# A change to a kernel

A Trainium2 kernel in raw Bass. Each change is traced through the code before it is run; then its result is given, and at the end why.

## The inputs

The reference program's inputs, by name, type and shape:

~~~text
L0_attn_x: float32 [2, 1024, 128]
L0_attn_Wq: float32 [128, 128]
L0_attn_bq: float32 [128]
L0_attn_Wk: float32 [128, 128]
L0_attn_bk: float32 [128]
L0_attn_Wv: float32 [128, 128]
L0_attn_bv: float32 [128]
L0_attn_Wo: float32 [128, 128]
L0_attn_bo: float32 [128]
L0_attn_attn_scale: float32 [1]
L0_ffn_gate_weight: float32 [32, 128]
L0_ffn_e_score_correction_bias: float32 [32]
L0_ffn_experts_gate_up: float32 [32, 128, 128]
L0_ffn_experts_down: float32 [32, 128, 64]
L0_ffn_shared_gate_w: float32 [128, 128]
L0_ffn_shared_up_w: float32 [128, 128]
L0_ffn_shared_down_w: float32 [128, 128]
~~~

## The kernel

This version passes the check below. Parts that the changes do not touch are left out, as marked.

~~~python
import concourse.bass as bass
from concourse import mybir
from concourse.alu_op_type import AluOpType as ALU
from contextlib import ExitStack
P = 128
B, T, C = 2, 1024, 128
HEADS, D = 16, 8
CHUNK = 64
E, I, TOP_K = 32, 64, 6
N_GROUP, TOPK_GROUP = 8, 4
ROUTE_SCALE = 2.5
EPS = 1e-5
BANK = 512
NTOK = B * T
NT = NTOK // P
NC = NTOK // BANK
KT = T // P
HG = 4
GPB = HEADS // HG
NG = B * GPB
STRIP = P // HG
NS = 3
NPAIR = E // 2
WIDE_G = N_GROUP + 8 - TOPK_GROUP
WIDE_E = E + 8 - TOP_K
NU = NPAIR + 1
ROWS_QK = 48
MROW = 96
K_MAX = 72
K_EXP = MROW + 3
ONES = float.fromhex("0x1.007f000000000p+0")
def max_units():
    units = []
    for qt in range(KT - 1, -1, -1):
        n = T - P * qt
        for part, (k0, m) in enumerate([(P * qt, min(n, BANK)), (P * qt + BANK, n - BANK)]):
            if m <= 0:
                continue
            per = BANK // m if BANK % m == 0 else 1
            for j in range(0, HG, per):
                units.append(([(j + a, qt, k0, m, a * m) for a in range(per)], m, part))
    return units
# ... lines 43 to 54 left out
MAXU, EXPU = max_units(), exp_units()
NM = len(MAXU) + 1
NE = len(EXPU)
EXPS_UP_TO = {kt: sum(u[0] >= kt for u in EXPU) for kt in range(KT)}
PIECE = 256
PIECES = [(kt, c0) for kt in range(KT - 1, -1, -1) for c0 in range(0, P * (kt + 1), PIECE)]
NV = len(PIECES)
PIECES_UP_TO = {kt: sum(p[0] >= kt for p in PIECES) for kt in range(KT)}
UPPER_DONE = PIECES_UP_TO[KT // 2]
QUAD = 4
TAIL = ([("out", 0, t) for t in range(QUAD)] + [("turn", 0, 0), ("proj", 0, 0)]
        + [("out", 1, t) for t in range(QUAD)] + [("turn", 1, 0), ("x1T", 0, 0), ("proj", 1, 0), ("logit", 0, 0),
                                                  ("x1T", 1, 0), ("logit", 1, 0), ("comb", 1, 0)])
TAIL_AT = dict(zip([*range(14), 18, 20, 31], range(len(TAIL))))
NORM_AT = (7, 14)
ROUTER_AT = 22
LAST = -3e38
def attention_order():
    ev, mm, vv = ([(g, n) for g in range(NG) for n in range(k)] for k in (NE, NM, NV))
    hop, rows_latency, load = 240, 4500, 6000
    LEAD = 1.5
# ... lines 76 to 78 left out
    act_todo, pe_order, act_order, masks_before = [], [], [], []
# ... lines 80 to 83 left out
    def run_act(until):
        nonlocal act
        while act_todo:
            what, g, n, ready, cost = min(act_todo, key=lambda a: max(a[3], act))
            start = max(ready, act)
            if start > until:
                return
            act_todo.remove((what, g, n, ready, cost))
            act = start + cost
            act_order.append((what, g, n))
            {"x": x_done, "c": copied, "t": {}}[what][g, n] = act + hop
    def ready_e():
        k = i["e"]
        g, n = ev[k]
        kt = EXPU[n][0]
        out = max(m_done.get((g, NM - 1), 1e18) + rows_latency, x_done.get(ev[k - 2], 1e18) if k >= 2 else 0)
        order = KT * g + KT - 1 - kt
        if order >= 2:
            pg, pk = (order - 2) // KT, KT - 1 - (order - 2) % KT
            out = max(out, v_done.get((pg, PIECES_UP_TO[pk] - 1), 1e18) - 300)
        return out
# ... lines 105 to 115 left out
    def ready_v():
        g, n = vv[i["v"]]
        kt, c0 = PIECES[n]
        out = x_done.get((g, EXPS_UP_TO[kt] - 1), 1e18) + (1200 if n + 1 == PIECES_UP_TO[kt] else 0)
        if kt == KT - 1:
            out = max(out, copied.get((g - 1, c0 // BANK), 1e18))
        return out
    def ready_t():
        return tail_ready if i["m"] == len(mm) else 1e18
    while any(i[k] < len(s) for k, s in streams.items()):
# ... lines 126 to 151 left out
        elif k == "t":
            kind, q, _ = TAIL[i[k]]
            if kind == "x1T":
                masks_before.append(sum(x_done.get((g, EXPS_UP_TO[kt] - 1), 1e18) <= t - 1500
                                        for g in range(NG) for kt in range(KT)))
            t += {"proj": 900, "logit": 400, "comb": 500}.get(kind, 250)
            tail_ready = t + lag[kind]
            if kind == "proj":
                x1_ready = t + 3500
            if i[k] + 1 < len(TAIL) and TAIL[i[k] + 1][0] == "x1T":
                tail_ready = max(tail_ready, x1_ready)
            if i[k] + 1 < len(TAIL) and TAIL[i[k] + 1][0] == "comb":
                tail_ready = t + 24000
            if kind in ("turn", "x1T", "logit", "comb"):
                act_todo.append(("t", 0, i[k], t + hop, 500))
# ... lines 167 to 179 left out
def build(nc, a, out):
    f32, bf16, f32r = mybir.dt.float32, mybir.dt.bfloat16, mybir.dt.float32r
    u32 = mybir.dt.uint32
    ACT, AX = mybir.ActivationFunctionType, mybir.AxisListType
    ctx = ExitStack()
    with ctx:
        def sb(name, shape, dt):
            return ctx.enter_context(nc.sbuf_tensor(name, shape, dt))
        def sem(name):
            return ctx.enter_context(nc.semaphore(name))
        ident = sb("ident", [P, P], f32)
        identb = sb("identb", [P, P], bf16)
# ... lines 192 to 202 left out
        rows_q = sb("rows_q", [P, NS, HG * T], bf16)
        rows_k = sb("rows_k", [P, NS, HG * T], bf16)
# ... lines 205 to 211 left out
        ve, half, rstd = (sb(n, [P, NT], f32) for n in ("ve", "half", "rstd"))
        csum, cs2 = sb("csum", [P, KT], f32), sb("cs2", [P, KT], f32)
        with ExitStack() as early:
            def first(name, shape, dt):
                return early.enter_context(nc.sbuf_tensor(name, shape, dt))
# ... lines 217 to 222 left out
        sg, au, hh, moT = (sb(n, [P, 2, BANK], f32) for n in ("sg", "au", "hh", "moT"))
        hhi, hlo = (sb(n, [P, 2, BANK], f32r) for n in ("hhi", "hlo"))
        yy = sb("yy", [P, 2, QUAD, C], f32)
# ... lines 226 to 229 left out
        at = [0]
        def piece_of(n):
            at[0] += n
            return work[:, at[0] - n:at[0]]
        sc, sfc, comb, ex = (piece_of(KT * E) for _ in range(4))
        cres = piece_of(KT * E)
        gs, g_rest = (piece_of(KT * WIDE_G).rearrange("p (t g) -> p t g", g=WIDE_G) for _ in range(2))
        msk, rest = (piece_of(KT * WIDE_E).rearrange("p (t e) -> p t e", e=WIDE_E) for _ in range(2))
        keep = piece_of(KT * N_GROUP).rearrange("p (t g) -> p t g", g=N_GROUP)
        g8, m8 = (piece_of(KT * 8).rearrange("p (t k) -> p t k", k=8) for _ in range(2))
        cpart = rows_k[:, NS - 1, 0:KT * 3 * E].rearrange("p (t h e) -> p t h e", h=3, e=E)
        combT = rows_q[0:3 * E, NS - 1, 0:NTOK]
        sel = rows_q[0:3 * E, NS - 1, NTOK:NTOK + NPAIR * P]
        ps = ctx.enter_context(nc.psum_tensor("ps", [P, 8 * BANK], f32))
        def bank(n, cols=BANK, at=0):
            return ps[:, n * BANK + at:n * BANK + at + cols]
        s_wq = sem("s_wq")
        s_w = sem("s_w")
        s_xt = [sem(f"s_xt{n}") for n in range(NC)]
        s_c = sem("s_c")
        s_c2 = sem("s_c2")
        s_mw = sem("s_mw")
        s_gw = [sem("s_gw0"), sem("s_gw1")]
        s_bqs = sem("s_bqs")
        s_pj = sem("s_pj")
# ... lines 255 to 269 left out
        s_st = sem("s_st")
        s_ex = sem("s_ex")
# ... lines 272 to 274 left out
        s_gs = sem("s_gs")
        s_t1, s_rc, s_at, s_t2, s_aT, s_wo = (sem(n) for n in ("s_t1", "s_rc", "s_at", "s_t2", "s_aT", "s_wo"))
        s_r, s_bn, s_mv, s_ve, s_rs, s_hf, s_x1 = (sem(n) for n in ("s_r", "s_bn", "s_mv", "s_ve", "s_rs", "s_hf", "s_x1"))
        s_t3, s_hi, s_lo, s_lg, s_sig, s_rt, s_cp, s_ct, s_cT = (
            sem(n) for n in ("s_t3", "s_hi", "s_lo", "s_lg", "s_sig", "s_rt", "s_cp", "s_ct", "s_cT"))
        s_g, s_u, s_cb, s_sg, s_au, s_hh, s_hhi, s_hlo, s_dn, s_mo, s_t4, s_y4 = (
            sem(n) for n in ("s_g", "s_u", "s_cb", "s_sg", "s_au", "s_hh", "s_hhi", "s_hlo", "s_dn", "s_mo", "s_t4", "s_y4"))
        s_y, s_xb, s_gl, s_mk, s_lk = sem("s_y"), sem("s_xb"), sem("s_gl"), sem("s_mk"), sem("s_lk")
        s_out = [sem("s_out0"), sem("s_out1")]
        s_tc = [sem("s_tc6"), sem("s_tc7")]
        scr = a["scratch"]
        def pairs(i):
            return i - i // NU
        def wait_read(eng, i):
            if i % NU < NPAIR:
                eng.wait_ge(s_au, pairs(i + 1))
            else:
                eng.wait_ge(s_hh, i + 1)
        TOP = 6 + NM % 2
        FIRST_BANKS = (6, 7, 0, 1)
        def max_bank(g, n):
            return FIRST_BANKS[n % len(FIRST_BANKS)] if g == 0 else 6 + n % 2
        ACC, BACK = 6, 7
        BACK_AT = {33: 0, 38: 1, 55: 2}
        SUM_AT = {at + 2: n for at, n in BACK_AT.items()}
        ROOT_AT = {NORM_AT[0] + 1: (2, 2 * QUAD), NORM_AT[1] + 1: (3, 3 * QUAD),
                   **{at + 2: (4 + n, QUAD * n) for at, n in SUM_AT.items()}, NC * NU: (7, 3 * QUAD)}
        def tail_bank(b, k):
            which = k % 2 if b == 0 else 1
            return s_tc[which], bank(6 + which)
        def tail_count(b, k):
            return k // 2 + 1 if b == 0 else len(TAIL) // 2 + k + 1
        def wait_step(eng, b, k):
            eng.wait_ge(tail_bank(b, k)[0], tail_count(b, k))
        pe_order, act_order, masks_before, _ = attention_order()
        block = ctx.enter_context(nc.Block())
        @block.sync
        def _(sp):
            def load_chunk(n):
                sp.dma_start(xT[:, n * BANK:(n + 1) * BANK], a["xT"][:, n * BANK:(n + 1) * BANK]).then_inc(s_xt[n], 16)
# ... lines 315 to 357 left out
            sp.dma_start(gate_w[:, :], a["gateT"]).then_inc(s_c2, 16)
            sp.dma_start(ebias[:, :], a["ebias"].to_broadcast([P, E])).then_inc(s_c2, 16)
            def load_unit(u):
                if u >= 2:
                    sp.wait_ge(s_gs, 2 * (u - 1))
                sp.dma_start(w_raw[:, u % 2, :], a["unitT"][:, u, :]).then_inc(s_gw[u % 2], 16)
            def store_max(g):
                s = g % NS
                sp.wait_ge(s_mh, g + 1)
                for h in range(3):
                    sp.dma_start(rows_q[MROW + h:MROW + h + 1, s, :], mh[:, h, :]).then_inc(s_mrow[s], 16)
            u = 0
            for g in range(NG):
                store_max(g)
                if 1 <= g <= NG - NS:
                    sp.wait_ge(s_st, NE * g)
                    load_rows(g + NS - 1)
                for _ in range(3):
                    if u < NU:
                        load_unit(u)
                        u += 1
                if g == NG - 2:
                    sp.wait_ge(s_st, NE * (NG - 2))
                    sp.dma_start(sel, a["sel"]).then_inc(s_mw, 16)
            for n in range(NC):
                sp.wait_ge(s_y, QUAD * (n + 1))
                sp.dma_start(out[n * BANK:(n + 1) * BANK, :].rearrange("(t p) c -> p t c", p=P),
                             yy[:, n % 2, :, :]).then_inc(s_out[n % 2], 16)
            for s in range(2):
                sp.wait_ge(s_out[s], 16 * NC // 2)
        @block.gpsimd
        def _(pool):
            for s in range(1, NS):
                pool.memset(rows_q[0:MROW, s, :].bitcast(f32), 0.0).then_inc(s_zero, 1)
                pool.memset(rows_k[0:MROW, s, :].bitcast(f32), 0.0).then_inc(s_zero, 1)
                pool.wait_ge(s_zero, 3 * s - 1)
                pool.memset(rows_k[MROW:P, s, :].bitcast(f32), ONES).then_inc(s_zero, 1)
                pool.wait_ge(s_zero, 3 * s)
            pool.memset(half[:, :], -0.5).then_inc(s_hf, 1)
# ... lines 397 to 400 left out
            def values(g):
                pool.wait_ge(s_v, 2 * (g // GPB + 1))
                if g >= 2:
                    pool.wait_ge(s_pv, NV * (g - 1))
                c0 = (g % GPB) * STRIP
                src = V[:, (g // GPB) * KT:(g // GPB + 1) * KT, c0:c0 + STRIP]
                pool.tensor_copy(Vg[:, g % 2, :, :, 0:D],
                                 src.rearrange("p k (j d) -> p k j d", d=D)).then_inc(s_vg, 1)
                pool.wait_ge(s_vg, g + 1)
# ... lines 410 to 421 left out
            def split_unit(u):
                pool.wait_ge(s_gw[u % 2], 16 * (u // 2 + 1))
                pool.tensor_copy(w_hi[:, u, :], w_raw[:, u % 2, :]).then_inc(s_gs, 1)
                pool.wait_ge(s_gs, 2 * u + 1)
                pool.tensor_tensor(w_lo[:, u, :], w_raw[:, u % 2, :], w_hi[:, u, :], ALU.subtract).then_inc(s_gs, 1)
                pool.wait_ge(s_gs, 2 * u + 2)
            def root(n, at, k):
                pool.wait_ge(s_ve, n + 1)
                pool.tensor_tensor(rstd[:, at:at + k], ve[:, at:at + k], half[:, at:at + k], ALU.pow).then_inc(s_rs, 1)
                pool.wait_ge(s_rs, n + 1)
# ... lines 432 to 448 left out
            def low_part(i):
                pool.wait_ge(s_hhi, i + 1)
                if i >= 2:
                    pool.wait_ge(s_dn, i - 1)
                pool.tensor_tensor(hlo[:, i % 2, :], hh[:, i % 2, :], hhi[:, i % 2, :], ALU.subtract).then_inc(s_hlo, 1)
# ... lines 454 to 460 left out
        def _(act):
# ... lines 462 to 471 left out
            def exponentials(g, n):
                kt, j, per, stride = EXPU[n]
                cols = P * (kt + 1)
                act.wait_ge(s_st, NE * g + n + 1)
                if KT * g + KT - 1 - kt >= 2:
                    pg, pk = (g, kt + 2) if kt + 2 < KT else (g - 1, kt + 2 - KT)
                    act.wait_ge(s_pv, NV * pg + PIECES_UP_TO[pk])
                src = ps[:, (n % 2) * 2 * BANK:(n % 2 + 1) * 2 * BANK]
                if per > 1:
                    src = src[:, 0:per * stride].rearrange("p (j n) -> p j n", j=per)[:, :, 0:cols]
                    dst = probs[:, (KT - 1 - kt) % 2, :].rearrange("p (j n) -> p j n", j=HG)[:, j:j + per, 0:cols]
                else:
                    src = src[:, 0:cols]
                    dst = probs[:, (KT - 1 - kt) % 2, j * T:j * T + cols]
                act.activation(dst, src, ACT.Exp).then_inc(s_ex, 1)
            def copy_output(g, h):
                act.wait_ge(s_pv, NV * g + (UPPER_DONE if h else NV))
                act.copy(oT[:, g, h * BANK:(h + 1) * BANK], bank(4 + h)).then_inc(s_ea[h], 1)
            def tail_step(b, k):
                kind, q, _ = TAIL[k]
                n, (o, src) = 2 * b + q, tail_bank(b, k)
                if kind == "turn":
                    act.wait_ge(s_t2, n + 1)
                    act.copy(attT[:, :], src).then_inc(o, 1)
                elif kind == "x1T":
                    act.wait_ge(s_t3, n + 1)
                    if n == 0:
                        act.wait_ge(s_vg, NG)
                    act.copy(x1hi[:, n * BANK:(n + 1) * BANK], src).then_inc(s_hi, 1)
                elif kind == "logit":
                    act.wait_ge(s_lg, n + 1)
                    if n == 2:
                        act.wait_ge(s_cp, 1)
                    act.activation(ex[:, q * QUAD * E:(q + 1) * QUAD * E], src[:, 0:QUAD * E], ACT.Exp,
                                   scale=-1.0).then_inc(o, 1)
                elif kind == "comb":
                    act.wait_ge(s_ct, b + 1)
                    act.copy(combT[:, b * T:(b + 1) * T], src[0:3 * E, :].bitcast(bf16)).then_inc(s_cT, 1)
            for kind, g, n in act_order:
                if kind == "x":
                    exponentials(g, n)
# ... lines 513 to 516 left out
            def expert_sum(n):
                act.wait_ge(s_dn, NU * (n + 1))
                if n >= 2:
                    act.wait_ge(s_t4, n - 1)
                act.copy(moT[:, n % 2, :], bank(ACC)).then_inc(s_mo, 1)
            def high_part(i):
                act.wait_ge(s_hh, i + 1)
                if i >= 2:
                    act.wait_ge(s_dn, i - 1)
                act.copy(hhi[:, i % 2, :], hh[:, i % 2, :]).then_inc(s_hhi, 1)
# ... lines 527 to 540 left out
        def _(dve):
# ... lines 542 to 587 left out
            def link(*steps):
                if count[0]:
                    dve.wait_ge(s_lk, count[0])
                for step in steps:
                    step().then_inc(s_lk, 1)
                count[0] += len(steps)
# ... lines 594 to 607 left out
            def residual(b, k):
                n, (done, src) = 2 * b + TAIL[k][1], tail_bank(b, k)
                dve.wait_ge(s_wo, n + 1)
                quad = x[:, QUAD * n:QUAD * (n + 1), :]
                dve.tensor_tensor(quad, src.rearrange("p (t c) -> p t c", c=C), quad, ALU.add).then_inc(done, 1)
            def statistics(b, k):
                n, (done, _) = 2 * b + TAIL[k][1], tail_bank(b, k)
                dve.wait_ge(done, tail_count(b, k))
                for t in range(QUAD * n, QUAD * (n + 1)):
                    dve.bn_stats(stats[:, t, :], x[:, t, :]).then_inc(s_bn, 1)
            def aggregate(n, before):
                dve.wait_ge(s_bn, before + QUAD)
                for t in range(QUAD * n, QUAD * (n + 1)):
                    dve.bn_aggr(mv[:, t, :], stats[:, t, :]).then_inc(s_mv, 1)
                dve.wait_ge(s_mv, before + QUAD)
                quad = slice(QUAD * n, QUAD * (n + 1))
                dve.tensor_scalar(ve[:, quad], mv[:, quad, 1], EPS, None, ALU.add).then_inc(s_ve, 1)
            def first_norm(n, before):
                dve.wait_ge(s_rs, before + 1)
                for t in range(QUAD * n, QUAD * (n + 1)):
                    dve.tensor_scalar(x[:, t, :], x[:, t, :], mv[:, t, 0:1], rstd[:, t:t + 1],
                                      ALU.subtract, ALU.mult).then_inc(s_x1, 1)
            def x1_low(b, k):
                n, (done, src) = 2 * b + TAIL[k][1], tail_bank(b, k)
                dve.wait_ge(s_hi, n + 1)
                cols = slice(n * BANK, (n + 1) * BANK)
                dve.tensor_tensor(x1lo[:, cols], src, x1hi[:, cols], ALU.subtract).then_inc(done, 1)
            sc3, sfc3, comb3, cres3 = (v.rearrange("p (t e) -> p t e", e=E) for v in (sc, sfc, comb, cres))
            per = E // N_GROUP
            by_token = [P, KT, E]
            def router(b, n):
                if n == 0:
                    for q in range(2):
                        k = TAIL.index(("logit", q, 0))
                        dve.wait_ge(tail_bank(b, k)[0], tail_count(b, k))
                    link(lambda: dve.tensor_scalar(ex, ex, 1.0, None, ALU.add))
                    link(lambda: dve.reciprocal(sc, ex))
                    if b == 0:
                        link(lambda: dve.memset(gs[:, :, N_GROUP:], LAST))
                        link(lambda: dve.memset(msk[:, :, E:], LAST))
                elif n == 1:
                    link(lambda: dve.tensor_tensor(sfc3, sc3, ebias[:, :].unsqueeze(1).to_broadcast(by_token), ALU.add))
                    link(lambda: dve.tensor_reduce(gs[:, :, 0:N_GROUP], sfc.rearrange("p (t g e) -> p t g e", e=per, g=N_GROUP),
                                                   AX.X, ALU.max))
                elif n == 2:
                    link(*(lambda t=t: dve.max(g8[:, t, :], gs[:, t, 0:N_GROUP]) for t in range(KT)))
                elif n == 3:
                    link(lambda: dve.memset(g8[:, :, TOPK_GROUP:], LAST))
                    link(*(lambda t=t: dve.match_replace(g_rest[:, t, :], g8[:, t, :], gs[:, t, :], LAST) for t in range(KT)))
                elif n == 4:
                    link(lambda: dve.tensor_tensor(keep, gs[:, :, 0:N_GROUP], g_rest[:, :, 0:N_GROUP], ALU.not_equal))
                    link(lambda: dve.tensor_tensor(
                        msk[:, :, 0:E].rearrange("p t (g e) -> p t g e", e=per),
                        sfc.rearrange("p (t g e) -> p t g e", e=per, g=N_GROUP),
                        keep.unsqueeze(3).to_broadcast([P, KT, N_GROUP, per]), ALU.mult))
                elif n == 5:
                    link(*(lambda t=t: dve.max(m8[:, t, :], msk[:, t, 0:E]) for t in range(KT)))
                elif n == 6:
                    link(lambda: dve.memset(m8[:, :, TOP_K:], LAST))
                    link(*(lambda t=t: dve.match_replace(rest[:, t, :], m8[:, t, :], msk[:, t, :], LAST) for t in range(KT)))
                elif n == 7:
                    link(lambda: dve.tensor_tensor(comb3, msk[:, :, 0:E], rest[:, :, 0:E], ALU.not_equal))
                    link(lambda: dve.tensor_tensor(comb, comb, sc, ALU.mult))
                elif n == 8:
                    link(lambda: dve.tensor_reduce(csum[:, :], comb3, AX.X, ALU.add))
                    link(lambda: dve.tensor_scalar(csum[:, :], csum[:, :], 1e-20, None, ALU.add))
                    link(lambda: dve.reciprocal(cs2[:, :], csum[:, :]))
                    link(lambda: dve.scalar_tensor_tensor(comb3, comb3, ROUTE_SCALE, cs2[:, :].unsqueeze(2).to_broadcast(by_token),
                                                          ALU.mult, ALU.mult))
                elif n == 9:
                    if b:
                        dve.wait_ge(s_ct, 1)
                    link(lambda: dve.tensor_copy(cpart[:, :, 0, :], comb3))
                    link(lambda: dve.tensor_tensor(cres3, comb3, cpart[:, :, 0, :], ALU.subtract))
                elif n == 10:
                    link(lambda: dve.tensor_copy(cpart[:, :, 1, :], cres3))
                    dve.wait_ge(s_lk, count[0])
                    dve.tensor_tensor(cpart[:, :, 2, :], cres3, cpart[:, :, 1, :], ALU.subtract).then_inc(s_cp, 1)
            def tail(b, at):
                k = TAIL_AT.get(at - 1)
                if k is not None and TAIL[k][0] == "out":
                    output(b, k)
                elif k is not None and TAIL[k][0] == "proj":
                    residual(b, k)
                elif k is not None and TAIL[k][0] == "x1T":
                    x1_low(b, k)
                for q, first_at in enumerate(NORM_AT):
                    p = TAIL.index(("proj", q, 0))
                    n = 2 * b + q
                    if at == first_at:
                        statistics(b, p)
                    elif at == first_at + 1:
                        aggregate(n, QUAD * n)
                    elif at == first_at + 3:
                        first_norm(n, n)
                if ROUTER_AT <= at <= ROUTER_AT + 10:
                    router(b, at - ROUTER_AT)
            for at_ in range(ROUTER_AT + 11):
                tail(0, at_)
            def second_sum(n):
                dve.wait_ge(s_t4, n + 1)
                if n >= 2:
                    dve.wait_ge(s_out[n % 2], 16 * (n // 2))
                dve.tensor_tensor(yy[:, n % 2, :, :], bank(BACK).rearrange("p (t c) -> p t c", c=C),
                                  x[:, QUAD * n:QUAD * (n + 1), :], ALU.add).then_inc(s_y4, 1)
            def second_norm(n, step):
                if step == 0:
                    second_sum(n)
                elif step == 1:
                    dve.wait_ge(s_y4, n + 1)
                    for t in range(QUAD * n, QUAD * (n + 1)):
                        dve.bn_stats(stats[:, t, :], yy[:, n % 2, t % QUAD, :]).then_inc(s_bn, 1)
                elif step == 2:
                    aggregate(n, QUAD * (4 + n))
                else:
                    dve.wait_ge(s_rs, (4 + n) + 1)
                    for t in range(QUAD * n, QUAD * (n + 1)):
                        y = yy[:, n % 2, t % QUAD, :]
                        dve.tensor_scalar(y, y, mv[:, t, 0:1], rstd[:, t:t + 1], ALU.subtract, ALU.mult).then_inc(s_y, 1)
            for i in range(NC * NU):
                n, u = i // NU, i % NU
                if i < ROUTER_AT + 11:
                    tail(1, i)
                for first_at, m in SUM_AT.items():
                    if i - first_at in (0, 1, 2, 4):
                        second_norm(m, i - first_at)
                dve.wait_ge(s_sg, i + 1)
                dve.wait_ge(s_u, i + 1)
                if i >= 2:
                    dve.wait_ge(s_hlo, i - 1)
                if u < NPAIR:
                    dve.tensor_tensor(au[:, i % 2, :], bank(2 + i % 2), sg[:, i % 2, :], ALU.mult).then_inc(s_au, 1)
                    dve.wait_ge(s_au, pairs(i + 1))
                    dve.wait_ge(s_cb, pairs(i + 1))
                    dve.tensor_tensor(hh[:, i % 2, :], bank(4 + i % 2), au[:, i % 2, :], ALU.mult).then_inc(s_hh, 1)
                else:
                    dve.tensor_tensor(hh[:, i % 2, :], bank(2 + i % 2), sg[:, i % 2, :], ALU.mult).then_inc(s_hh, 1)
            for step in (0, 1, 2, 4):
                second_norm(NC - 1, step)
        @block.tensor
        def _(pe):
# ... lines 749 to 766 left out
            def max_unit(g, n):
                s = g % NS
                if n == 0:
                    pe.wait_ge(s_rows[s], 96 * (g // NS + 1))
                if g == 0 and n == 2:
                    pe.wait_ge(s_q32, 4 * NC)
                turn = len(FIRST_BANKS) if g == 0 else 2
                if n >= turn and n < NM - 1:
                    pe.wait_ge(s_mxd, (NM - 1) * g + n + 1 - turn)
                elif g >= 1 and n == 0:
                    pe.wait_ge(s_mxd, (NM - 1) * g)
                elif g >= 1:
                    pe.wait_ge(s_mc, 3 * g - 1)
                if n == NM - 1:
                    pe.wait_ge(s_mxc, g + 1)
                    pe.transpose(bank(TOP, P)[0:HG * KT, :], mx[:, 0, :, :].rearrange("p j q -> p (j q)"),
                                 ident[:, :]).then_inc(s_sm, 1)
                    return
                cells, _, part = MAXU[n]
                for j, qt, k0, m, at in cells:
                    q = rows_q[0:K_MAX, s, j * T + qt * P:j * T + (qt + 1) * P]
                    mm = pe.matmul(bank(max_bank(g, n), m, at), q, rows_k[0:K_MAX, s, j * T + k0:j * T + k0 + m],
                                   start=True, stop=part == 1)
                    if part == 0:
                        mm = pe.matmul(bank(max_bank(g, n), P, at), identb[:, :], mask_qk[:, :], start=False, stop=True)
                mm.then_inc(s_sm, 1)
            def exp_unit(g, n):
                s = g % NS
                kt, j0, per, stride = EXPU[n]
                if n == 0:
                    pe.wait_ge(s_rows[s], 96 * (g // NS + 1))
                    pe.wait_ge(s_mrow[s], 48 * (g // NS + 1))
                if g == 0 and n == 1:
                    pe.wait_ge(s_v, NC)
                if NE * g + n >= 2:
                    pe.wait_ge(s_ex, NE * g + n - 1)
                cols = P * (kt + 1)
                for a_ in range(per):
                    j = j0 + a_
                    base = (n % 2) * 2 * BANK + a_ * stride
                    k = rows_k[0:K_EXP, s, j * T + kt * P:j * T + (kt + 1) * P]
                    for c0 in range(0, cols, BANK):
                        m = min(BANK, cols - c0)
                        mm = pe.matmul(ps[:, base + c0:base + c0 + m], k, rows_q[0:K_EXP, s, j * T + c0:j * T + c0 + m],
                                       start=True, stop=True)
                mm.then_inc(s_st, 1)
            def values(g, n):
                kt, c0 = PIECES[n]
                if kt == KT - 1:
                    pe.wait_ge(s_vg, g + 1)
                    if g >= 1:
                        pe.wait_ge(s_ea[c0 // BANK], g)
                pe.wait_ge(s_ex, NE * g + EXPS_UP_TO[kt])
                if n + 1 == PIECES_UP_TO[kt]:
                    pe.wait_ge(s_mk, 2 * (KT * g + KT - kt))
                m = min(PIECE, P * (kt + 1) - c0)
                for j in range(HG):
                    mm = pe.matmul(ps[STRIP * j:STRIP * (j + 1), 4 * BANK + c0:4 * BANK + c0 + m],
                                   Vg[:, g % 2, kt, j, :], probs[:, (KT - 1 - kt) % 2, j * T + c0:j * T + c0 + m],
                                   start=kt == KT - 1 and c0 % BANK == 0, stop=n + 1 in (UPPER_DONE, NV),
                                   tile_position=(0, STRIP * j), skip_group_check=True)
                mm.then_inc(s_pv, 1)
            def tail_step(b, k):
                kind, q, i = TAIL[k]
                n, (done, dst) = 2 * b + q, tail_bank(b, k)
                if b == 0 and k < 2:
                    pe.wait_ge(*((s_mxd, (NM - 1) * NG) if k == 0 else (s_mc, 3 * NG - 1)))
                else:
                    pe.wait_ge(done, tail_count(b, k) - 1)
                if kind == "out":
                    if q == 0 and i == 0:
                        for h in range(2):
                            pe.wait_ge(s_ea[h], GPB * (b + 1))
                    t = QUAD * q + i
                    for g in range(GPB):
                        mm = pe.transpose(dst[:, g * P:(g + 1) * P], oT[:, b * GPB + g, t * P:(t + 1) * P], ident[:, :])
                    mm.then_inc(s_t1, 1)
                elif kind == "turn":
                    last = TAIL.index(("out", q, QUAD - 1))
                    wait_step(pe, b, last)
                    wait_step(pe, b, last - 1)
                    for t in range(QUAD):
                        mm = pe.transpose(dst[:, t * P:(t + 1) * P], att[:, t * C:(t + 1) * C], ident[:, :])
                    mm.then_inc(s_t2, 1)
                elif kind == "proj":
                    wait_step(pe, b, TAIL.index(("turn", q, 0)))
                    for t in range(QUAD):
                        mm = pe.matmul(dst[:, t * P:(t + 1) * P], attT[:, t * P:(t + 1) * P], wo[:, :],
                                       start=True, stop=True)
                    mm.then_inc(s_wo, 1)
                elif kind == "x1T":
                    pe.wait_ge(s_x1, QUAD * (n + 1))
                    for t in range(QUAD):
                        mm = pe.transpose(dst[:, t * P:(t + 1) * P], x[:, QUAD * n + t, :], ident[:, :])
                    mm.then_inc(s_t3, 1)
                elif kind == "logit":
                    wait_step(pe, b, TAIL.index(("x1T", q, 0)))
                    pe.wait_ge(s_gl, 2)
                    for t in range(QUAD):
                        cols = slice((QUAD * n + t) * P, (QUAD * n + t + 1) * P)
                        o = dst[:, t * E:(t + 1) * E]
                        pe.matmul(o, x1hi[:, cols], gate_hi[:, :], start=True, stop=False)
                        pe.matmul(o, x1hi[:, cols], gate_lo[:, :], start=False, stop=False)
                        mm = pe.matmul(o, x1lo[:, cols], gate_hi[:, :], start=False, stop=True)
                    mm.then_inc(s_lg, 1)
                else:
                    pe.wait_ge(s_cp, b + 1)
                    for t in range(KT):
                        mm = pe.transpose(dst.bitcast(bf16)[0:3 * E, t * P:(t + 1) * P],
                                          cpart[:, t, :, :].rearrange("p h e -> p (h e)"), identb[:, :])
                    mm.then_inc(s_ct, 1)
            for kind, g, n in pe_order:
                if kind == "e":
                    exp_unit(g, n)
                elif kind == "m":
                    max_unit(g, n)
                elif kind == "v":
                    values(g, n)
                else:
                    tail_step(g, n)
            def up(i):
                n, u = i // NU, i % NU
                cols = slice(n * BANK, (n + 1) * BANK)
                for half_, dst, ready in ((0, bank(i % 2), s_g), (1, bank(2 + i % 2), s_u)):
                    if i >= 2 and half_ == 0:
                        pe.wait_ge(s_sg, i - 1)
                    if i >= 2 and half_ == 1:
                        wait_read(pe, i - 2)
                    w = slice(half_ * P, (half_ + 1) * P)
                    pe.matmul(dst, w_hi[:, u, w], x1hi[:, cols], start=True, stop=False)
                    pe.matmul(dst, w_hi[:, u, w], x1lo[:, cols], start=False, stop=False)
                    pe.matmul(dst, w_lo[:, u, w], x1hi[:, cols], start=False, stop=True).then_inc(ready, 1)
                if u < NPAIR:
                    if i >= 2:
                        pe.wait_ge(s_hh, i - 1)
                    if u == 0:
                        pe.wait_ge(s_cT, n // 2 + 1)
                    pe.matmul(bank(4 + i % 2), sel[:, u * P:(u + 1) * P], combT[:, cols],
                              start=True, stop=True).then_inc(s_cb, 1)
            def down(i):
                n, u = i // NU, i % NU
                pe.wait_ge(s_hlo, i + 1)
                if u == 0 and n >= 1:
                    pe.wait_ge(s_mo, n)
                w = slice(2 * P, 3 * P)
                pe.matmul(bank(ACC), w_hi[:, u, w], hhi[:, i % 2, :], start=u == 0, stop=False)
                pe.matmul(bank(ACC), w_lo[:, u, w], hhi[:, i % 2, :], start=False, stop=False)
                pe.matmul(bank(ACC), w_hi[:, u, w], hlo[:, i % 2, :], start=False, stop=u == NU - 1).then_inc(s_dn, 1)
            def back(n):
                pe.wait_ge(s_mo, n + 1)
                pe.wait_ge(*((s_y4, n) if n else (s_cT, 2)))
                for t in range(QUAD):
                    mm = pe.transpose(bank(BACK, P, t * P), moT[:, n % 2, t * P:(t + 1) * P], ident[:, :])
                mm.then_inc(s_t4, 1)
            pe.wait_ge(s_gs, 2 * NU)
            pe.wait_ge(s_mw, 16)
            for h in range(2):
                pe.wait_ge(s_ea[h], NG)
            for i in range(NC * NU + 2):
                if i < NC * NU:
                    up(i)
                if i in BACK_AT:
                    back(BACK_AT[i])
# ... lines 930 to 934 left out
def kernel(**inputs):
# ... lines 936 to 941 left out
    def by_depth(w):
        return w.reshape(GPB, HG, D, -1).transpose(0, 2, 1, 3).reshape(C, -1)
# ... lines 944 to 947 left out
    at = np.arange(P)
    qb, kb = (at // CHUNK * CHUNK)[:, None], (at // CHUNK * CHUNK)[None, :]
    masked = (qb >= kb) & (at[None, :] - at[:, None] - 2 * (kb - qb) >= 1)
    mask = np.where(masked, np.float32(-3e38), np.float32(0)).astype(ml_dtypes.bfloat16)
    e, u, half = np.ogrid[0:3 * E, 0:NPAIR, 0:P]
    arrays = {
        "x": tokens, "xT": tokens.T,
        "wqT": by_depth(v["L0_attn_Wq"]).T, "wkT": by_depth(v["L0_attn_Wk"]).T,
# ... lines 956 to 961 left out
                                 np.concatenate([down, v["L0_ffn_shared_down_w"].T[:, None, :]], 1)], 2),
        "ident": np.eye(P, dtype=np.float32), "ident_bf16": np.eye(P, dtype=ml_dtypes.bfloat16),
        "mask_qk": mask,
        "sel": (e % E == 2 * u + half // I).reshape(3 * E, NPAIR * P).astype(ml_dtypes.bfloat16),
    }
    nc = bacc.Bacc("TRN2", target_bir_lowering=False, num_devices=1)
    feeds, a = {}, {}
    for name, array in arrays.items():
        array = np.ascontiguousarray(array)
        feeds[f"in_{name}"] = array
        a[name] = nc.dram_tensor(f"in_{name}", array.shape, mb.dt.from_np(array.dtype), kind="ExternalInput").ap()
    a["scratch"] = nc.dram_tensor("scratch", (2, B, 3, C, T), mb.dt.bfloat16).ap()
    out = nc.dram_tensor("out", (NTOK, C), mb.dt.float32, kind="ExternalOutput").ap()
    build(nc, a, out)
    r = run(nc, [feeds], core_ids=[0])
    return r.results[0]["out"].reshape(B, T, C)
~~~

## The check

Each version is built for the chip and then run in the instruction-level simulator with its race detector on. The run must end, and the outputs must be finite and agree with the reference within bounds. A version can fail by a data race, a semaphore race, a deadlock, NaN or inf, wrong values, a read of memory that it has not written, or a refusal by the build. The simulator fills memory that was never written with NaN and refuses most reads of bytes that still belong to an earlier tile.

## Change 1, to the kernel above

~~~diff
--- before.py
+++ after.py
@@ -64,10 +64,10 @@
 QUAD = 4
 TAIL = ([("out", 0, t) for t in range(QUAD)] + [("turn", 0, 0), ("proj", 0, 0)]
         + [("out", 1, t) for t in range(QUAD)] + [("turn", 1, 0), ("x1T", 0, 0), ("proj", 1, 0), ("logit", 0, 0),
-                                                  ("x1T", 1, 0), ("logit", 1, 0), ("comb", 1, 0)])
-TAIL_AT = dict(zip([*range(14), 18, 20, 31], range(len(TAIL))))
+                                                  ("x1T", 1, 0), ("logit", 1, 0), ("comb", 0, 0), ("comb", 1, 0)])
+TAIL_AT = dict(zip([*range(14), 18, 20, 30, 31], range(len(TAIL))))
 NORM_AT = (7, 14)
-ROUTER_AT = 22
+ROUTER_AT, ROUTER_SLICES = 21, 8
 LAST = -3e38
 def attention_order():
     ev, mm, vv = ([(g, n) for g in range(NG) for n in range(k)] for k in (NE, NM, NV))
@@ -154,13 +154,13 @@
             if kind == "x1T":
                 masks_before.append(sum(x_done.get((g, EXPS_UP_TO[kt] - 1), 1e18) <= t - 1500
                                         for g in range(NG) for kt in range(KT)))
-            t += {"proj": 900, "logit": 400, "comb": 500}.get(kind, 250)
+            t += {"proj": 900, "logit": 400, "comb": 250}.get(kind, 250)
             tail_ready = t + lag[kind]
             if kind == "proj":
                 x1_ready = t + 3500
             if i[k] + 1 < len(TAIL) and TAIL[i[k] + 1][0] == "x1T":
                 tail_ready = max(tail_ready, x1_ready)
-            if i[k] + 1 < len(TAIL) and TAIL[i[k] + 1][0] == "comb":
+            if kind == "logit" and TAIL[i[k] + 1][0] == "comb":
                 tail_ready = t + 24000
             if kind in ("turn", "x1T", "logit", "comb"):
                 act_todo.append(("t", 0, i[k], t + hop, 500))
@@ -232,14 +232,14 @@
             at[0] += n
             return work[:, at[0] - n:at[0]]
         sc, sfc, comb, ex = (piece_of(KT * E) for _ in range(4))
-        cres = piece_of(KT * E)
+        comb3 = comb.rearrange("p (t e) -> p t e", e=E)
         gs, g_rest = (piece_of(KT * WIDE_G).rearrange("p (t g) -> p t g", g=WIDE_G) for _ in range(2))
         msk, rest = (piece_of(KT * WIDE_E).rearrange("p (t e) -> p t e", e=WIDE_E) for _ in range(2))
         keep = piece_of(KT * N_GROUP).rearrange("p (t g) -> p t g", g=N_GROUP)
         g8, m8 = (piece_of(KT * 8).rearrange("p (t k) -> p t k", k=8) for _ in range(2))
-        cpart = rows_k[:, NS - 1, 0:KT * 3 * E].rearrange("p (t h e) -> p t h e", h=3, e=E)
-        combT = rows_q[0:3 * E, NS - 1, 0:NTOK]
-        sel = rows_q[0:3 * E, NS - 1, NTOK:NTOK + NPAIR * P]
+        combT = rows_q[0:E, NS - 1, :].bitcast(f32)
+        comb_rows = rows_k[:, NS - 1, :].bitcast(f32).rearrange("p (s t) -> p s t", t=BANK)
+        CB = HG * T // 2 // BANK
         ps = ctx.enter_context(nc.psum_tensor("ps", [P, 8 * BANK], f32))
         def bank(n, cols=BANK, at=0):
             return ps[:, n * BANK + at:n * BANK + at + cols]
@@ -248,7 +248,8 @@
         s_xt = [sem(f"s_xt{n}") for n in range(NC)]
         s_c = sem("s_c")
         s_c2 = sem("s_c2")
-        s_mw = sem("s_mw")
+        s_cw = [sem(f"s_cw{n}") for n in range(NC)]
+        s_cb = [sem(f"s_cb{n}") for n in range(CB)]
         s_gw = [sem("s_gw0"), sem("s_gw1")]
         s_bqs = sem("s_bqs")
         s_pj = sem("s_pj")
@@ -277,8 +278,8 @@
         s_r, s_bn, s_mv, s_ve, s_rs, s_hf, s_x1 = (sem(n) for n in ("s_r", "s_bn", "s_mv", "s_ve", "s_rs", "s_hf", "s_x1"))
         s_t3, s_hi, s_lo, s_lg, s_sig, s_rt, s_cp, s_ct, s_cT = (
             sem(n) for n in ("s_t3", "s_hi", "s_lo", "s_lg", "s_sig", "s_rt", "s_cp", "s_ct", "s_cT"))
-        s_g, s_u, s_cb, s_sg, s_au, s_hh, s_hhi, s_hlo, s_dn, s_mo, s_t4, s_y4 = (
-            sem(n) for n in ("s_g", "s_u", "s_cb", "s_sg", "s_au", "s_hh", "s_hhi", "s_hlo", "s_dn", "s_mo", "s_t4", "s_y4"))
+        s_g, s_u, s_sg, s_au, s_hh, s_hhi, s_hlo, s_dn, s_mo, s_t4, s_y4 = (
+            sem(n) for n in ("s_g", "s_u", "s_sg", "s_au", "s_hh", "s_hhi", "s_hlo", "s_dn", "s_mo", "s_t4", "s_y4"))
         s_y, s_xb, s_gl, s_mk, s_lk = sem("s_y"), sem("s_xb"), sem("s_gl"), sem("s_mk"), sem("s_lk")
         s_out = [sem("s_out0"), sem("s_out1")]
         s_tc = [sem("s_tc6"), sem("s_tc7")]
@@ -297,6 +298,7 @@
         ACC, BACK = 6, 7
         BACK_AT = {33: 0, 38: 1, 55: 2}
         SUM_AT = {at + 2: n for at, n in BACK_AT.items()}
+        STORE_AT = {at + 9: n for at, n in SUM_AT.items() if n < NC - 2}
         ROOT_AT = {NORM_AT[0] + 1: (2, 2 * QUAD), NORM_AT[1] + 1: (3, 3 * QUAD),
                    **{at + 2: (4 + n, QUAD * n) for at, n in SUM_AT.items()}, NC * NU: (7, 3 * QUAD)}
         def tail_bank(b, k):
@@ -366,6 +368,10 @@
                 sp.wait_ge(s_mh, g + 1)
                 for h in range(3):
                     sp.dma_start(rows_q[MROW + h:MROW + h + 1, s, :], mh[:, h, :]).then_inc(s_mrow[s], 16)
+            def store_output(n):
+                sp.wait_ge(s_y, QUAD * (n + 1))
+                sp.dma_start(out[n * BANK:(n + 1) * BANK, :].rearrange("(t p) c -> p t c", p=P),
+                             yy[:, n % 2, :, :]).then_inc(s_out[n % 2], 16)
             u = 0
             for g in range(NG):
                 store_max(g)
@@ -376,13 +382,22 @@
                     if u < NU:
                         load_unit(u)
                         u += 1
-                if g == NG - 2:
-                    sp.wait_ge(s_st, NE * (NG - 2))
-                    sp.dma_start(sel, a["sel"]).then_inc(s_mw, 16)
+            sp.wait_ge(s_st, NE * (NG - 2))
             for n in range(NC):
-                sp.wait_ge(s_y, QUAD * (n + 1))
-                sp.dma_start(out[n * BANK:(n + 1) * BANK, :].rearrange("(t p) c -> p t c", p=P),
-                             yy[:, n % 2, :, :]).then_inc(s_out[n % 2], 16)
+                sp.wait_ge(s_cw[n], 16)
+                for u in range(NPAIR):
+                    p, i = NPAIR * n + u, NU * n + u
+                    if i in STORE_AT:
+                        store_output(STORE_AT[i])
+                    if p >= CB:
+                        q = p - CB
+                        sp.wait_ge(s_hh, q + q // NPAIR + 1)
+                    for e in range(2):
+                        sp.dma_start(comb_rows[e * I:(e + 1) * I, p % CB, :],
+                                     a["weights"][2 * u + e:2 * u + e + 1, n * BANK:(n + 1) * BANK]
+                                     .to_broadcast([I, BANK])).then_inc(s_cb[p % CB], 16)
+            store_output(NC - 2)
+            store_output(NC - 1)
             for s in range(2):
                 sp.wait_ge(s_out[s], 16 * NC // 2)
         @block.gpsimd
@@ -505,8 +520,11 @@
                     act.activation(ex[:, q * QUAD * E:(q + 1) * QUAD * E], src[:, 0:QUAD * E], ACT.Exp,
                                    scale=-1.0).then_inc(o, 1)
                 elif kind == "comb":
-                    act.wait_ge(s_ct, b + 1)
-                    act.copy(combT[:, b * T:(b + 1) * T], src[0:3 * E, :].bitcast(bf16)).then_inc(s_cT, 1)
+                    act.wait_ge(s_ct, n + 1)
+                    cols = slice(n * BANK, (n + 1) * BANK)
+                    act.copy(combT[:, cols], src[0:E, :]).then_inc(o, 1)
+                    act.wait_ge(o, tail_count(b, k))
+                    act.dma_start(a["weights"][:, cols], combT[:, cols]).then_inc(s_cw[n], 16)
             for kind, g, n in act_order:
                 if kind == "x":
                     exponentials(g, n)
@@ -632,7 +650,7 @@
                 dve.wait_ge(s_hi, n + 1)
                 cols = slice(n * BANK, (n + 1) * BANK)
                 dve.tensor_tensor(x1lo[:, cols], src, x1hi[:, cols], ALU.subtract).then_inc(done, 1)
-            sc3, sfc3, comb3, cres3 = (v.rearrange("p (t e) -> p t e", e=E) for v in (sc, sfc, comb, cres))
+            sc3, sfc3 = (v.rearrange("p (t e) -> p t e", e=E) for v in (sc, sfc))
             per = E // N_GROUP
             by_token = [P, KT, E]
             def router(b, n):
@@ -654,35 +672,28 @@
                 elif n == 3:
                     link(lambda: dve.memset(g8[:, :, TOPK_GROUP:], LAST))
                     link(*(lambda t=t: dve.match_replace(g_rest[:, t, :], g8[:, t, :], gs[:, t, :], LAST) for t in range(KT)))
-                elif n == 4:
                     link(lambda: dve.tensor_tensor(keep, gs[:, :, 0:N_GROUP], g_rest[:, :, 0:N_GROUP], ALU.not_equal))
                     link(lambda: dve.tensor_tensor(
                         msk[:, :, 0:E].rearrange("p t (g e) -> p t g e", e=per),
                         sfc.rearrange("p (t g e) -> p t g e", e=per, g=N_GROUP),
                         keep.unsqueeze(3).to_broadcast([P, KT, N_GROUP, per]), ALU.mult))
+                elif n == 4:
+                    link(*(lambda t=t: dve.max(m8[:, t, :], msk[:, t, 0:E]) for t in range(KT)))
                 elif n == 5:
-                    link(*(lambda t=t: dve.max(m8[:, t, :], msk[:, t, 0:E]) for t in range(KT)))
-                elif n == 6:
                     link(lambda: dve.memset(m8[:, :, TOP_K:], LAST))
                     link(*(lambda t=t: dve.match_replace(rest[:, t, :], m8[:, t, :], msk[:, t, :], LAST) for t in range(KT)))
-                elif n == 7:
+                elif n == 6:
+                    if b:
+                        dve.wait_ge(s_ct, 2)
                     link(lambda: dve.tensor_tensor(comb3, msk[:, :, 0:E], rest[:, :, 0:E], ALU.not_equal))
                     link(lambda: dve.tensor_tensor(comb, comb, sc, ALU.mult))
-                elif n == 8:
+                elif n == 7:
                     link(lambda: dve.tensor_reduce(csum[:, :], comb3, AX.X, ALU.add))
                     link(lambda: dve.tensor_scalar(csum[:, :], csum[:, :], 1e-20, None, ALU.add))
                     link(lambda: dve.reciprocal(cs2[:, :], csum[:, :]))
-                    link(lambda: dve.scalar_tensor_tensor(comb3, comb3, ROUTE_SCALE, cs2[:, :].unsqueeze(2).to_broadcast(by_token),
-                                                          ALU.mult, ALU.mult))
-                elif n == 9:
-                    if b:
-                        dve.wait_ge(s_ct, 1)
-                    link(lambda: dve.tensor_copy(cpart[:, :, 0, :], comb3))
-                    link(lambda: dve.tensor_tensor(cres3, comb3, cpart[:, :, 0, :], ALU.subtract))
-                elif n == 10:
-                    link(lambda: dve.tensor_copy(cpart[:, :, 1, :], cres3))
                     dve.wait_ge(s_lk, count[0])
-                    dve.tensor_tensor(cpart[:, :, 2, :], cres3, cpart[:, :, 1, :], ALU.subtract).then_inc(s_cp, 1)
+                    dve.scalar_tensor_tensor(comb3, comb3, ROUTE_SCALE, cs2[:, :].unsqueeze(2).to_broadcast(by_token),
+                                             ALU.mult, ALU.mult).then_inc(s_cp, 1)
             def tail(b, at):
                 k = TAIL_AT.get(at - 1)
                 if k is not None and TAIL[k][0] == "out":
@@ -700,9 +711,9 @@
                         aggregate(n, QUAD * n)
                     elif at == first_at + 3:
                         first_norm(n, n)
-                if ROUTER_AT <= at <= ROUTER_AT + 10:
+                if ROUTER_AT <= at < ROUTER_AT + ROUTER_SLICES:
                     router(b, at - ROUTER_AT)
-            for at_ in range(ROUTER_AT + 11):
+            for at_ in range(ROUTER_AT + ROUTER_SLICES):
                 tail(0, at_)
             def second_sum(n):
                 dve.wait_ge(s_t4, n + 1)
@@ -726,7 +737,7 @@
                         dve.tensor_scalar(y, y, mv[:, t, 0:1], rstd[:, t:t + 1], ALU.subtract, ALU.mult).then_inc(s_y, 1)
             for i in range(NC * NU):
                 n, u = i // NU, i % NU
-                if i < ROUTER_AT + 11:
+                if i < ROUTER_AT + ROUTER_SLICES:
                     tail(1, i)
                 for first_at, m in SUM_AT.items():
                     if i - first_at in (0, 1, 2, 4):
@@ -738,8 +749,9 @@
                 if u < NPAIR:
                     dve.tensor_tensor(au[:, i % 2, :], bank(2 + i % 2), sg[:, i % 2, :], ALU.mult).then_inc(s_au, 1)
                     dve.wait_ge(s_au, pairs(i + 1))
-                    dve.wait_ge(s_cb, pairs(i + 1))
-                    dve.tensor_tensor(hh[:, i % 2, :], bank(4 + i % 2), au[:, i % 2, :], ALU.mult).then_inc(s_hh, 1)
+                    p = NPAIR * n + u
+                    dve.wait_ge(s_cb[p % CB], 32 * (p // CB + 1))
+                    dve.tensor_tensor(hh[:, i % 2, :], comb_rows[:, p % CB, :], au[:, i % 2, :], ALU.mult).then_inc(s_hh, 1)
                 else:
                     dve.tensor_tensor(hh[:, i % 2, :], bank(2 + i % 2), sg[:, i % 2, :], ALU.mult).then_inc(s_hh, 1)
             for step in (0, 1, 2, 4):
@@ -871,19 +883,9 @@
                     mm.then_inc(s_lg, 1)
                 else:
                     pe.wait_ge(s_cp, b + 1)
-                    for t in range(KT):
-                        mm = pe.transpose(dst.bitcast(bf16)[0:3 * E, t * P:(t + 1) * P],
-                                          cpart[:, t, :, :].rearrange("p h e -> p (h e)"), identb[:, :])
+                    for t in range(QUAD):
+                        mm = pe.transpose(dst[0:E, t * P:(t + 1) * P], comb3[:, QUAD * q + t, :], ident[:, :])
                     mm.then_inc(s_ct, 1)
-            for kind, g, n in pe_order:
-                if kind == "e":
-                    exp_unit(g, n)
-                elif kind == "m":
-                    max_unit(g, n)
-                elif kind == "v":
-                    values(g, n)
-                else:
-                    tail_step(g, n)
             def up(i):
                 n, u = i // NU, i % NU
                 cols = slice(n * BANK, (n + 1) * BANK)
@@ -896,13 +898,21 @@
                     pe.matmul(dst, w_hi[:, u, w], x1hi[:, cols], start=True, stop=False)
                     pe.matmul(dst, w_hi[:, u, w], x1lo[:, cols], start=False, stop=False)
                     pe.matmul(dst, w_lo[:, u, w], x1hi[:, cols], start=False, stop=True).then_inc(ready, 1)
-                if u < NPAIR:
-                    if i >= 2:
-                        pe.wait_ge(s_hh, i - 1)
-                    if u == 0:
-                        pe.wait_ge(s_cT, n // 2 + 1)
-                    pe.matmul(bank(4 + i % 2), sel[:, u * P:(u + 1) * P], combT[:, cols],
-                              start=True, stop=True).then_inc(s_cb, 1)
+            for kind, g, n in pe_order:
+                if kind == "e":
+                    exp_unit(g, n)
+                elif kind == "m":
+                    max_unit(g, n)
+                elif kind == "v":
+                    i = n - (NV - 2)
+                    if g == NG - 1 and i in (0, 1):
+                        if i == 0:
+                            pe.wait_ge(s_gs, 2 * NU)
+                            pe.wait_ge(s_ex, NE * NG)
+                        up(i)
+                    values(g, n)
+                else:
+                    tail_step(g, n)
             def down(i):
                 n, u = i // NU, i % NU
                 pe.wait_ge(s_hlo, i + 1)
@@ -914,16 +924,17 @@
                 pe.matmul(bank(ACC), w_hi[:, u, w], hlo[:, i % 2, :], start=False, stop=u == NU - 1).then_inc(s_dn, 1)
             def back(n):
                 pe.wait_ge(s_mo, n + 1)
-                pe.wait_ge(*((s_y4, n) if n else (s_cT, 2)))
+                if n == 0:
+                    wait_step(pe, 1, TAIL.index(("comb", 1, 0)))
+                else:
+                    pe.wait_ge(s_y4, n)
                 for t in range(QUAD):
                     mm = pe.transpose(bank(BACK, P, t * P), moT[:, n % 2, t * P:(t + 1) * P], ident[:, :])
                 mm.then_inc(s_t4, 1)
-            pe.wait_ge(s_gs, 2 * NU)
-            pe.wait_ge(s_mw, 16)
             for h in range(2):
                 pe.wait_ge(s_ea[h], NG)
             for i in range(NC * NU + 2):
-                if i < NC * NU:
+                if 2 <= i < NC * NU:
                     up(i)
                 if i in BACK_AT:
                     back(BACK_AT[i])
@@ -949,7 +960,6 @@
     qb, kb = (at // CHUNK * CHUNK)[:, None], (at // CHUNK * CHUNK)[None, :]
     masked = (qb >= kb) & (at[None, :] - at[:, None] - 2 * (kb - qb) >= 1)
     mask = np.where(masked, np.float32(-3e38), np.float32(0)).astype(ml_dtypes.bfloat16)
-    e, u, half = np.ogrid[0:3 * E, 0:NPAIR, 0:P]
     arrays = {
         "x": tokens, "xT": tokens.T,
         "wqT": by_depth(v["L0_attn_Wq"]).T, "wkT": by_depth(v["L0_attn_Wk"]).T,
@@ -962,7 +972,6 @@
                                  np.concatenate([down, v["L0_ffn_shared_down_w"].T[:, None, :]], 1)], 2),
         "ident": np.eye(P, dtype=np.float32), "ident_bf16": np.eye(P, dtype=ml_dtypes.bfloat16),
         "mask_qk": mask,
-        "sel": (e % E == 2 * u + half // I).reshape(3 * E, NPAIR * P).astype(ml_dtypes.bfloat16),
     }
     nc = bacc.Bacc("TRN2", target_bir_lowering=False, num_devices=1)
     feeds, a = {}, {}
@@ -971,6 +980,7 @@
         feeds[f"in_{name}"] = array
         a[name] = nc.dram_tensor(f"in_{name}", array.shape, mb.dt.from_np(array.dtype), kind="ExternalInput").ap()
     a["scratch"] = nc.dram_tensor("scratch", (2, B, 3, C, T), mb.dt.bfloat16).ap()
+    a["weights"] = nc.dram_tensor("weights", (E, NTOK), mb.dt.float32).ap()
     out = nc.dram_tensor("out", (NTOK, C), mb.dt.float32, kind="ExternalOutput").ap()
     build(nc, a, out)
     r = run(nc, [feeds], core_ids=[0])
~~~

### Trace

1. Hunks in order.
- `TAIL` gains `("comb", 0, 0)` (18 entries); `TAIL_AT` gains 30. `ROUTER_AT` is 21, with 8 slices.
- `attention_order`: comb cost and delay condition.
- `cres`, `cpart`, `sel` go. `combT` becomes an f32 view of `rows_q[0:E, 2]`; `comb_rows` is an f32 view of `rows_k[:, 2]`; `CB` = 4*1024//2//512 = 4.
- `s_mw` goes. `s_cw[4]` and `s_cb[4]` arrive; the single `s_cb` goes.
- `STORE_AT` and `store_output` are added. SP broadcasts weights from DRAM.
- ACT comb: copy, wait, DMA to `a["weights"]`.
- The DVE router is condensed; the last op increments `s_cp`. `hh` reads `comb_rows` instead of banks 4/5.
- PE: comb transposes four f32 tiles. `up` loses its selection matmul. `up(0)` and `up(1)` move ahead of the last two value pieces. `back(0)` waits on a comb step.

2. Tail counts. The indices are out 0-3, turn 4, proj 5, out 6-9, turn 10, x1T 11, proj 12, logit 13, x1T 14, logit 15, comb 16, comb 17. For b=0, even k uses bank 6 and odd k bank 7, nine steps each. comb k=16 waits `s_tc[0]` >= 8, given by x1T k=14 (14//2+1 = 8). k=17 waits `s_tc[1]` >= 8, given by logit k=15. For b=1, k=0 waits 9+0+1-1 = 9, and the ninth increment on bank 7 is comb k=17, which now does `.then_inc(o, 1)`. b=1 k=16 waits 25 and k=17 waits 26. The counts agree.

3. `s_ct` and `s_cp`. Each comb step increments `s_ct`, and ACT waits `n + 1` with n = 2b+q: 1, 2, 3, 4. The b=1 router rewrites `comb` in slice 6 after `dve.wait_ge(s_ct, 2)`, which covers both b=0 transposes. The in-place `scalar_tensor_tensor` is preceded by `dve.wait_ge(s_lk, count[0])`, so `cs2` has landed. It is outside `link`, but its next conflicting write sits behind `s_ct` 2, which follows `s_cp` 1. `cs2` and `csum` are rewritten in slice 7, later still.

4. Operands. `comb3[:, QUAD*q+t, :]` is [128, 32]; the output is `dst[0:E, 128 cols]`, four times 128 = 512 columns, one bank, with `ident` as for `x`. `combT` is [32, 2048] f32, exactly NTOK. ACT copies PSUM to SBUF. `hh` takes two SBUF inputs, both from partition 0, so they share a quadrant as the Trainium skill's VectorE page asks. `comb3` is now defined in `build`, so both the DVE and PE closures see it.

5. Does anyone still own the aliased slot? Slot 2 serves g = 2 and 5; `load_rows(g + NS - 1)` stops at group 7, in slot 1. SP waits `s_st` >= NE*6 before writing `comb_rows`, so `exp_unit(5, *)` has read it. ACT writes `combT` after `s_ct`, which follows PE's earlier matmuls: the TensorE page says they complete in program order. Whether all of group 5 precedes comb in `pe_order` is partly left out. The tail opens only when every maximum is issued and comb sits 24000 ns past the logits, so group 5 is long past.

6. The DRAM path. `act.copy(...).then_inc(o, 1)`, `act.wait_ge(o, tail_count(b, k))`, then the DMA with `s_cw[n]` += 16; SP waits 16 on that n. Each `s_cw` has one DMA. Write, landing and read are chained by full counts, as the DMA page demands.

7. The ring. Pair p puts two DMAs of 16 on `s_cb[p % 4]`; DVE waits 32*(p//4+1).
- p=0: 32.
- p=4: SP first waits `s_hh` >= 1, after unit 0 read slot 0; DVE waits 64.
- p=20: q=16, unit 17, wait 16+1+1 = 18, correct.
- p=63: q=59, wait 59+3+1 = 63, unit 62; DVE waits 32*16 = 512.

No later increment of a slot can be in flight before the earlier wait is met, because reuse needs the `hh` behind that wait. The two writes cover partitions 0-63 and 64-127, matching experts 2u and 2u+1.

8. Can SP stall the ring? `STORE_AT` = {44: 0, 49: 1}; 44 = 34+10 and 49 = 34+15, so both have u < 16 and are reached. At i=44 SP waits `s_y` >= 4, produced by DVE at i=39; SP has already supplied units through 43. At 49 it waits 8, produced at i=44, supplied. `second_sum(2)` at 57 needs `s_out[0]` 16, issued at 44. `second_sum(3)` needs `s_out[1]` 16, issued at 49. For n=2 SP waits `s_cw[2]`: DVE finishes the router at i=28, PE transposes at 30, and unit 34 is the first to need it. The weights for units up to 33 were already issued. No cycle.

9. Router at 21 for b=1: it waits for logit at PE position 20. x1T at position 18 is consumed by DVE at 19, the same gap of one. The ACT and PE loop lines placing tail steps are left out; PE's `up(20)` needs only units 18 and 19, which DVE has finished.

10. The moved `up(0)`, `up(1)`: PSUM. They write banks 0, 2 and 1, 3, the exp banks. `pe.wait_ge(s_ex, NE * NG)` says ACT has read every one. Values write banks 4 and 5 only.

11. Does that wait deadlock? NV = 4+4+3+3+2+2+1+1 = 20; the insertion is before piece 18 (kt=1). The last exps (kt=0) need `s_pv` >= NV*7 + PIECES_UP_TO[2] = 140+18, pieces 0-17, all before `up(0)`. But `exp_unit` for kt=0 must also precede piece 18 in `pe_order`. In the model it becomes ready at kt=2's values minus 300, while piece 18 needs the kt=1 exps plus 1200; a kt=1 exponential of 4*256 columns alone takes about 1 us. The exp comes first.

12. `s_gs` 2*NU there: SP issues three units per group, done by g=5. The Pool sequence is partly left out; its masks need exps, and its roots need proj steps that precede x1T.

13. What does `up(0)` read? `x1hi`/`x1lo` columns 0-511. Their order is PE's own `wait_step` on x1T in logit k=13, if that step lies earlier in `pe_order`. The tail starts once the last maxima are issued, ahead of group 7's exps and values (roughly 20 us of ACT work). The exact place depends on left-out lines; the printed delays favour logit 0 well before piece 18.

14. Removed waits. `s_cT` had guarded bank 6 for `down(0)`. Now `down(0)` waits `s_hlo` 1, from `hh(0)`, from `s_cb[0]`, from `s_cw[0]`, from the ACT copy of bank 6: closed. Bank 7 for `back(0)` is closed by `wait_step(pe, 1, comb 1)`, count 27. The removed `s_hh` wait protected banks 4/5, now unused; banks 2/3 keep `wait_read`. `sg(0)` may see `s_g` early, yet ACT reaches it only after `copy_output`, which waits all of `s_pv`.

15. Weighing. No printed line yields a failure. The riskiest new access is `up(0)` in attention: `s_ex` closes its banks, and logit 0's `wait_step` closes `x1lo`, subject to the generated order. The forecast is a pass, with the remaining doubt on that order.

Verdict before the run: it passes the check (chance of passing: 80 in 100).

### Result

The version passed the check.

## Why change 1 passed

A near version deadlocked:

~~~text
DeadlockException: Deadlock detected!
simulate(): machine quiescent with 18 timeline(s) still parked — deadlock:
  core 0 I-1088: parked on SemWait { wait: SyncWait { sync_type: semaphore, id: 156, ant_name: Some("s_ve"), wait_mode: sem_ge_imm, wait_value: Some(8), wait_reg: None }, receive_overhead_ns: 35 }
  core 0 I-3704: parked on SemWait { wait: SyncWait { sync_type: semaphore, id: 186, ant_name: Some("s_out1"), wait_mode: sem_ge_imm, wait_value: Some(16), wait_reg: None }, receive_overhead_ns: 7 }
[cut]
~~~

From that version to this one:

~~~diff
--- before.py
+++ after.py
@@ -299,5 +299,5 @@
         BACK_AT = {33: 0, 38: 1, 55: 2}
         SUM_AT = {at + 2: n for at, n in BACK_AT.items()}
-        STORE_AT = {at + 10: n for at, n in SUM_AT.items() if n < NC - 2}
+        STORE_AT = {at + 9: n for at, n in SUM_AT.items() if n < NC - 2}
         ROOT_AT = {NORM_AT[0] + 1: (2, 2 * QUAD), NORM_AT[1] + 1: (3, 3 * QUAD),
                    **{at + 2: (4 + n, QUAD * n) for at, n in SUM_AT.items()}, NC * NU: (7, 3 * QUAD)}
~~~

The easiest place to break is the store of block 1, now issued only when SP's loop over weight pairs meets its key. `SUM_AT` is {35: 0, 40: 1, 57: 2}, so `STORE_AT = {at + 9: ...}` gives {44: 0, 49: 1}. SP computes `i = NU * n + u` with `u in range(NPAIR)`, so u stops at 15 and i = 16, 33, 50 and 67 never occur. Key 49 is 34 + 15, the last pair of block 2, and it is met; key 44 is 34 + 10.

The near version's `at + 10` gives {45: 0, 50: 1}. Key 50 is 34 + 16, the shared unit, so `store_output(1)` is never called before the loop ends. `second_sum(3)` waits `s_out[1]` >= 16, which is the message's `s_out1` wait. `aggregate(3, ...)` then never gives the eighth `s_ve`, and Pool's last `root`, `NC * NU: (7, 3 * QUAD)`, parks on `s_ve` >= 8. SP's own `store_output(NC - 1)` needs `s_y` from that norm, so it likely waits too. The cycle comes from the code; the message confirms the two waits.

At key 49 SP waits `s_y` >= 8, given in DVE's iteration 44, whose weights were already issued, so the store also does not stall the ring.

The trace in hindsight. The forecast was right. Step 8 decided it: "44 = 34+10 and 49 = 34+15, so both have u < 16 and are reached".

Step 8 also says "weights for units up to 33 were already issued"; unit 33 is 17 + 16, a shared unit without weights, so the last is unit 32. Step 9 says "`up(20)` needs only units 18 and 19"; its waits are `s_sg` >= 19 and `wait_read(pe, 18)`, both unit 18.

Steps 5, 9, 11, 12, 13 and 14 rest partly on left-out lines, step 11 with a guessed shape for the kt=1 exponential. The simulator pass settles for this build the doubts on the early `up(0)`, its `s_ex` wait and logit 0's position; it settles nothing about the chip.

To carry over. When a one-off action is keyed to an index inside a loop that skips some indices, compute each key and check that the loop visits it. Then check that the wait at that key is fed by work already supplied.
